# A change to a kernel

A Trainium2 kernel in Tile for eight cores. Each change is traced through the code before it is run; then its result is given, and at the end why.

## The inputs

From the reference program:

~~~python
kernel_name = 'mk_recurrent_d1_jaxref_r8_95ae8a'
~~~

The reference program's inputs, by name, type and shape, before any split over the cores:

~~~text
L0_attn_x: bfloat16 [8, 256, 512]
L0_attn_Wq_down: bfloat16 [512, 64]
L0_attn_Wq_up: bfloat16 [64, 512]
L0_attn_Wq_rope: bfloat16 [512, 8192]
L0_attn_Wkv_down: bfloat16 [512, 64]
L0_attn_Wk_up: bfloat16 [64, 512]
L0_attn_Wv_up: bfloat16 [64, 512]
L0_attn_Wk_rope: bfloat16 [512, 64]
L0_attn_Wo: bfloat16 [512, 512]
L0_ffn_w1q: bfloat16 [1376, 128]
L0_ffn_a1: bfloat16 [2, 512]
L0_ffn_b1: bfloat16 [1376, 2]
L0_ffn_w3q: bfloat16 [1376, 128]
L0_ffn_a3: bfloat16 [2, 512]
L0_ffn_b3: bfloat16 [1376, 2]
L0_ffn_w2q: bfloat16 [512, 344]
L0_ffn_a2: bfloat16 [2, 1376]
L0_ffn_b2: bfloat16 [512, 2]
~~~

## The kernel

This version passes the check below.

~~~python
import concourse.bass as bass
import concourse.tile as tile
from concourse import mybir
from concourse.libnrt import PhysicalAddress, logical_to_physical_core_id, get_dma_mask_from_physical
BF = mybir.dt.bfloat16
F32 = mybir.dt.float32
I32 = mybir.dt.int32
ALU = mybir.AluOpType
ACTF = mybir.ActivationFunctionType
GROUPS = [list(range(8))]
S, D = 256, 512
NH, HD, ROPE = 128, 4, 64
NT = 128
SCALE = 1.0 / float((HD + ROPE) ** 0.5)
QT = [128, 128, 88]
WARM = 20
SHIFT = -64.0
LO, HI = 1e-37, 1e32
def input_shard_spec():
    return {"L0_attn_x": (("core_a", "core_b", "hbm"), None, None)}
def kernel(tc, ins, outs):
    nc = tc.nc
    out = outs[0]
    x = ins["L0_attn_x"]
    w = {k: ins[k] for k in ins}
    from contextlib import ExitStack
    with ExitStack() as es:
        cst = es.enter_context(tc.tile_pool(name="cst", bufs=1))
        wrk = es.enter_context(tc.tile_pool(name="wrk", bufs=3))
        ps_s = es.enter_context(tc.tile_pool(name="ps_s", bufs=2, space=bass.MemoryType.PSUM))
        ps_p = es.enter_context(tc.tile_pool(name="ps_p", bufs=2, space=bass.MemoryType.PSUM))
        ps_o = es.enter_context(tc.tile_pool(name="ps_o", bufs=1, space=bass.MemoryType.PSUM))
        ps_m = es.enter_context(tc.tile_pool(name="ps_m", bufs=1, space=bass.MemoryType.PSUM))
        def ct(name, shape, dt=BF):
            return cst.tile(shape, dt, name=name)
        xs = ct("xs", [128, 2, D])
        wd = ct("wd", [128, 4, 2, 64])
        wkr = ct("wkr", [128, 4, 2, 64])
        wqu = ct("wqu", [128, 8, 2, 64])
        wku = ct("wku", [128, 8, 2, 64])
        wvu = ct("wvu", [128, 512])
        wr = w["L0_attn_Wq_rope"].rearrange("(k p) c -> p k c", p=128)
        wq8 = [ct(f"wq{i}", [128, 4, 1024]) for i in range(8)]
        wq = [wq8[u // 2][:, :, (u % 2) * 512:(u % 2) * 512 + 512] for u in range(16)]
        bn, apad = ct("bn", [128, 12, 128]), ct("apad", [128, D + 12 * 128])
        wn = {nm: ct("wn" + nm, [128, 4, 3, 128]) for nm in ("1", "3")}
        w2n, b2n = ct("w2n", [128, 4, 384]), ct("b2n", [128, 4, 128])
        wo = ct("wo", [128, 4, D])
        mask8, mask = ct("mask8", [128, 8]), ct("mask", [128, 8, 128])
        ident, ones = ct("ident", [128, 128]), ct("ones", [128, 128])
        um = ct("um", [128, 2], F32)
        mhalf, shift, warm = ct("mhalf", [128, 2], F32), ct("shift", [128, 1], F32), ct("warm", [128, 2], F32)
        zeros = ct("zeros", [128, 256])
        st, mv = ct("st", [128, 2, 6], F32), ct("mv", [128, 2, 2], F32)
        ve, rstd = ct("ve", [128, 2], F32), ct("rstd", [128, 2], F32)
        xn, xnT = ct("xn", [128, 2, D]), ct("xnT", [128, 4, S])
        lat = ct("lat", [128, S])
        ka, kb = ct("ka", [128, 8, S]), ct("kb", [128, 8, S])
        qc = ct("qc", [128, 8, S])
        v = ct("v", [128, 2, NH, 5])
        every = [ct(f"every{p}", [128, 8, D]) for p in range(2)]
        u2s = [ct(f"u2s{p}", [128, 128]) for p in range(2)]
        flags, mine = ct("flags", [1, 8, 16], F32), ct("mine", [1, 16], F32)
        def load_wq(u, n=1):
            nc.sync.dma_start(out=wq8[u // 2][:, :, (u % 2) * 512:(u % 2 + n) * 512], in_=wr[:, :, u * 512:(u + n) * 512])
        def loads_first():
            kp = "(k p) c -> p k c"
            nc.sync.dma_start(out=xs[:, 0, :], in_=x[0, 0:128, :])
            nc.scalar.dma_start(out=xs[:, 1, :], in_=x[0, 128:256, :])
            nc.scalar.dma_start(out=wd[:, :, 0, :], in_=w["L0_attn_Wq_down"].rearrange(kp, p=128))
            nc.sync.dma_start(out=wd[:, :, 1, :], in_=w["L0_attn_Wkv_down"].rearrange(kp, p=128))
            load_wq(0)
            for r in range(2):
                nc.scalar.dma_start(out=wqu[0:64, :, r, :], in_=w["L0_attn_Wq_up"].rearrange("l (g c) -> l g c", g=8))
            for r in range(2):
                nc.sync.dma_start(out=wkr[:, :, r, :], in_=w["L0_attn_Wk_rope"].rearrange(kp, p=128))
            for r in range(2):
                nc.sync.dma_start(out=wku[64:128, :, r, :], in_=w["L0_attn_Wk_up"].rearrange("l (g c) -> l g c", g=8))
            nc.sync.dma_start(out=wvu[64:128, :], in_=w["L0_attn_Wv_up"][:, :])
            load_wq(1)
        def loads_rest():
            load_wq(2, 2)
            load_wq(4, 2)
            load_wq(6, 2)
            bv = bn[:].rearrange("p (c t) e -> p c t e", t=3)
            for j, nm in enumerate(("1", "3")):
                src = w[f"L0_ffn_w{nm}q"].rearrange("(c r) d -> c r d", c=4)
                bsrc = w[f"L0_ffn_b{nm}"].rearrange("(c r) d -> c r d", c=4)
                for t in range(3):
                    n = QT[t]
                    nc.sync.dma_start(out=wn[nm][0:n, :, t, :], in_=src[:, t * 128:t * 128 + n, :].rearrange("c p d -> p c d"))
                    nc.sync.dma_start(out=bv[0:n, :, t, 2 * j:2 * j + 2],
                                      in_=bsrc[:, t * 128:t * 128 + n, :].rearrange("c p d -> p c d"))
                load_wq(8 + 2 * j, 2)
            nc.sync.dma_start(out=apad[0:2, 0:D], in_=w["L0_ffn_a1"][:, :])
            nc.sync.dma_start(out=apad[2:4, 0:D], in_=w["L0_ffn_a3"][:, :])
            nc.sync.dma_start(out=apad[0:2, D:].rearrange("r (c n) -> r c n", c=4)[:, :, 0:344],
                              in_=w["L0_ffn_a2"].rearrange("r (c n) -> r c n", c=4))
            load_wq(12, 2)
            nc.sync.dma_start(out=w2n[:, :, 0:344], in_=w["L0_ffn_w2q"].rearrange("(t p) r -> p t r", p=128))
            nc.sync.dma_start(out=b2n[:, :, 0:2], in_=w["L0_ffn_b2"].rearrange("(t p) r -> p t r", p=128))
            load_wq(14, 2)
            nc.sync.dma_start(out=wo[:], in_=w["L0_attn_Wo"].rearrange("(k p) c -> p k c", p=128))
        def pool_consts():
            nc.gpsimd.memset(ident[:], 1.0)
            nc.gpsimd.affine_select(out=ident[:], in_=ident[:], compare_op=ALU.is_equal, fill=0.0,
                                    base=0, pattern=[[-1, 128]], channel_multiplier=1)
            nc.gpsimd.memset(mask8[:], 1.0)
            for lo, off in ((64, 0), (0, 4)):
                m = mask8[lo:lo + 64]
                nc.gpsimd.affine_select(out=m, in_=m, compare_op=ALU.is_ge, fill=0.0,
                                        base=-off, pattern=[[-8, 8]], channel_multiplier=1)
                nc.gpsimd.affine_select(out=m, in_=m, compare_op=ALU.is_ge, fill=0.0,
                                        base=off + 3, pattern=[[8, 8]], channel_multiplier=-1)
            nc.gpsimd.tensor_copy(mask[:, 0:4], mask8[:, 0:4].unsqueeze(2).to_broadcast([128, 4, 128]))
        def pool_rest():
            nc.gpsimd.memset(v[:, :, :, 4:5], 1.0)
            for lo, hi in ((1, 2), (2, 4), (4, 6), (6, 8)):
                if lo == 2:
                    nc.gpsimd.tensor_copy(mask[:, 4:8], mask8[:, 4:8].unsqueeze(2).to_broadcast([128, 4, 128]))
                nc.gpsimd.tensor_copy(ka[0:64, lo:hi], ka[0:64, 0:1].to_broadcast([64, hi - lo, S]))
                nc.gpsimd.tensor_copy(kb[64:128, lo:hi], kb[64:128, 0:1].to_broadcast([64, hi - lo, S]))
            nc.gpsimd.memset(bn[:], 0.0)
            for nm in ("1", "3"):
                nc.gpsimd.memset(wn[nm][64:128, :, 2, :], 0.0)
            nc.gpsimd.memset(apad[:], 0.0)
            nc.gpsimd.memset(w2n[:, :, 344:384], 0.0)
            nc.gpsimd.memset(b2n[:], 0.0)
            nc.gpsimd.memset(um[:], 0.5)
            for j in range(2):
                m = um[:, j:j + 1]
                nc.gpsimd.affine_select(out=m, in_=m, compare_op=ALU.is_ge, fill=0.0,
                                        base=-2 * j, pattern=[[0, 1]], channel_multiplier=1)
                nc.gpsimd.affine_select(out=m, in_=m, compare_op=ALU.is_ge, fill=0.0,
                                        base=2 * j + 1, pattern=[[0, 1]], channel_multiplier=-1)
            for p in range(2):
                nc.gpsimd.memset(u2s[p][:], 0.0)
            fold(xf[:], [xnT[:, k, :] for k in range(4)])
            nc.gpsimd.memset(ones[:], 1.0)
            nc.gpsimd.memset(flags[:], 0.0)
            nc.gpsimd.memset(mine[:], 0.0)
            for p in range(2):
                nc.gpsimd.memset(every[p][:], 0.0)
        def k_up(lo, hi, first=False):
            pt = ps_p.tile([128, 2, S], F32, name="pp")
            for g in range(lo, hi):
                nc.tensor.matmul(pt[:, g - lo, :], lhsT=wku[:, g].rearrange("p a c -> p (a c)"), rhs=lat[:], start=True, stop=True)
            (nc.scalar.copy if first else nc.vector.tensor_copy)(ka[64:128, lo:hi, :], pt[64:128, 0:hi - lo])
            nc.scalar.copy(kb[0:64, lo:hi, :], pt[0:64, 0:hi - lo])
        def q_up(lo, hi):
            pt = ps_p.tile([128, 2, S], F32, name="pp")
            for g in range(lo, hi):
                nc.tensor.matmul(pt[:, g - lo, :], lhsT=wqu[:, g].rearrange("p a c -> p (a c)"), rhs=lat[:], start=True, stop=True)
            nc.vector.tensor_copy(qc[:, lo:hi, :], pt[:, 0:hi - lo])
        def emit_v(kt):
            pt = ps_p.tile([128, 512], F32, name="pp")
            nc.tensor.matmul(pt[:], lhsT=lat[:, kt * 128:(kt + 1) * 128], rhs=wvu[:], start=True, stop=True)
            nc.vector.tensor_copy(v[:, kt, :, 0:4], pt[:].rearrange("p (h d) -> p h d", d=4))
        wT = {nm: ct("wT" + nm, [128, 12, 128]) for nm in ("1", "3", "b")}
        bT = wT["b"]
        w2T = ct("w2T", [128, 3, D])
        aT = ct("aT", [128, 4, 128])
        a2T = ct("a2T", [128, 12, 2])
        b2T = ct("b2T", [128, D])
        def tr4(dst, srcs):
            pt = ps_m.tile([128, 4, 128], BF, name="pm")
            for i, sr in enumerate(srcs):
                nc.tensor.transpose(pt[:, i, :], sr, ident[:])
            nc.vector.tensor_copy(dst, pt[:])
        def ffn_w(nm, c):
            def src(i):
                return bn[:, i, :] if nm == "b" else wn[nm][:, i // 3, i % 3, :]
            tr4(wT[nm][:, 4 * c:4 * c + 4, :], [src(4 * c + i) for i in range(4)])
        def ffn_w2(r):
            tr4(w2T[:, r, :].rearrange("p (t c) -> p t c", t=4), [w2n[:, t, r * 128:(r + 1) * 128] for t in range(4)])
        def ffn_a2():
            pt = ps_m.tile([128, 12, 2], F32, name="pm")
            for i in range(12):
                nc.tensor.matmul(pt[:, i, :], lhsT=apad[:, D + i * 128:D + (i + 1) * 128], rhs=ident[:, 0:2], start=True, stop=True)
            nc.vector.tensor_copy(a2T[:], pt[:])
        hid = ct("hid", [128, 12, S])
        hf = ct("hf", [128, 3, S])
        xf = ct("xf", [128, S])
        uu = [ct(f"uu{j}", [128, S]) for j in range(2)]
        gate = ct("gate", [128, 2, D], F32)
        def fold(dst, a):
            t0 = wrk.tile([128, S], BF, name="xf0", bufs=1)
            t1 = wrk.tile([128, S], BF, name="xf1", bufs=1)
            nc.gpsimd.tensor_add(t0[:], a[0], a[1])
            nc.gpsimd.tensor_add(t1[:], a[2], a[3])
            nc.gpsimd.tensor_add(dst, t0[:], t1[:])
        def ffn_pre():
            pt = ps_m.tile([128, S], F32, name="pm")
            for k in range(4):
                nc.tensor.matmul(pt[:], lhsT=aT[:, k, :], rhs=xnT[:, k, :], start=k == 0, stop=k == 3)
            for j in range(2):
                nc.vector.tensor_scalar(uu[j][:], pt[:], um[:, j:j + 1], None, ALU.mult)
        def ffn_h(i):
            pt = ps_m.tile([128, 2, S], F32, name="pm")
            for j, nm in enumerate(("1", "3")):
                nc.tensor.matmul(pt[:, j, :], lhsT=wT[nm][:, i, :], rhs=xf[:], start=True, stop=False)
                nc.tensor.matmul(pt[:, j, :], lhsT=bT[:, i, :], rhs=uu[j][:], start=False, stop=True)
            th = wrk.tile([128, S], F32, name="th")
            t1 = wrk.tile([128, S], F32, name="t1")
            nc.scalar.activation(th[:], pt[:, 0, :], ACTF.Tanh, scale=0.5)
            nc.vector.scalar_tensor_tensor(t1[:], th[:], 1.0, pt[:, 0, :], ALU.add, ALU.mult)
            nc.vector.scalar_tensor_tensor(hid[:, i, :], t1[:], 0.5, pt[:, 1, :], ALU.mult, ALU.mult)
            if i >= 9:
                r = i - 9
                fold(hf[:, r, :], [hid[:, r + 3 * c, :] for c in range(4)])
        u2t = [ct(f"u2t{p}", [128, 128]) for p in range(2)]
        def ffn_u2(p):
            u2 = ps_m.tile([128, 2], F32, name="pm")
            for i in range(12):
                nc.tensor.matmul(u2[:], lhsT=hid[:, i, p * NT:(p + 1) * NT], rhs=a2T[:, i, :], start=i == 0, stop=i == 11)
            nc.vector.tensor_scalar(u2s[p][:, 0:2], u2[:], 0.5, None, ALU.mult)
        def ffn_ut(p):
            ut = ps_m.tile([128, 128], BF, name="pm")
            nc.tensor.transpose(ut[:], u2s[p][:], ident[:])
            nc.vector.tensor_copy(u2t[p][:], ut[:])
        def ffn_f(p):
            f = ps_m.tile([128, D], F32, name="pm")
            for r in range(3):
                nc.tensor.matmul(f[:], lhsT=hf[:, r, p * NT:(p + 1) * NT], rhs=w2T[:, r, :], start=r == 0, stop=False)
            nc.tensor.matmul(f[:], lhsT=u2t[p][:], rhs=b2T[:], start=False, stop=True)
            th = wrk.tile([128, D], F32, name="thf", bufs=1)
            nc.scalar.activation(th[:], f[:], ACTF.Tanh, scale=0.5)
            t1 = wrk.tile([128, D], F32, name="t1f", bufs=1)
            nc.gpsimd.tensor_scalar(t1[:], th[:], 0.5, 0.5, ALU.mult, ALU.add)
            nc.vector.tensor_tensor(out=gate[:, p, :], in0=t1[:], in1=f[:], op=ALU.mult)
        def proj_mm(p, u):
            q = slice(p * NT, (p + 1) * NT)
            pp = ps_p.tile([128, 4, NT], F32, name="pp")
            for i in range(4):
                for k in range(4):
                    nc.tensor.matmul(pp[:, i, :], lhsT=wq[u][:, k, i * 128:(i + 1) * 128], rhs=xnT[:, k, q],
                                     start=k == 0, stop=k == 3)
            return pp
        def proj_unit(p, u, pp=None):
            q = slice(p * NT, (p + 1) * NT)
            g = u // 2
            x1 = wrk.tile([128, 4, NT], BF, name="x1")
            x2 = wrk.tile([128, 4, NT], BF, name="x2")
            mb = slice((u % 2) * 4, (u % 2) * 4 + 4)
            nc.vector.tensor_tensor(out=x1[64:128], in0=qc[64:128, g, q].unsqueeze(1).to_broadcast([64, 4, NT]),
                                    in1=mask[64:128, mb, :], op=ALU.mult)
            if pp is None:
                pp = proj_mm(p, u)
            nc.vector.tensor_copy(x1[0:64], pp[0:64])
            nc.vector.tensor_tensor(out=x2[0:64], in0=qc[0:64, g, q].unsqueeze(1).to_broadcast([64, 4, NT]),
                                    in1=mask[0:64, mb, :], op=ALU.mult)
            last = p == 1 and u >= 14
            (nc.vector.tensor_copy if last else nc.scalar.copy)(x2[64:128], pp[64:128])
            return x1, x2
        def scores(p, u, s, xt):
            g = u // 2
            kk = (ka, kb)[s]
            sc = ps_s.tile([128, 2, 512], F32, name="sc")
            for kt in range(2):
                nc.tensor.matmul(sc[:, kt, :], lhsT=kk[:, g, kt * 128:(kt + 1) * 128],
                                 rhs=xt[:].rearrange("p i q -> p (i q)"), start=True, stop=True)
            pe = wrk.tile([128, 2, 4, NT], BF, name="pe")
            nc.scalar.activation(pe[:].rearrange("p k i q -> p (k i q)"), sc[:].rearrange("p k n -> p (k n)"), ACTF.Exp, scale=SCALE, bias=shift[:])
            return pe
        def av(u, s, pe, o):
            for i in range(4):
                h = 8 * u + 2 * i + s
                for kt in range(2):
                    nc.tensor.matmul(o[:, h % 32, :], lhsT=pe[:, kt, i, :], rhs=v[:, kt, h, :], start=kt == 0, stop=kt == 1)
        def fallback(p, ob):
            q = slice(p * NT, (p + 1) * NT)
            with tc.For_i(0, 8, 1) as gi:
                kas = wrk.tile([128, S], BF, name="fka", bufs=1)
                kbs = wrk.tile([128, S], BF, name="fkb", bufs=1)
                qcs = wrk.tile([128, NT], BF, name="fqc", bufs=1)
                vs = wrk.tile([128, 2, 16, 5], BF, name="fv", bufs=1)
                ws = None
                nc.vector.tensor_copy(kas[:], ka[:, bass.ds(gi, 1), :].rearrange("p a s -> p (a s)"))
                nc.vector.tensor_copy(kbs[:], kb[:, bass.ds(gi, 1), :].rearrange("p a s -> p (a s)"))
                nc.vector.tensor_copy(qcs[:], qc[:, bass.ds(gi, 1), q].rearrange("p a s -> p (a s)"))
                nc.vector.tensor_copy(vs[:], v[:, :, bass.ds(gi * 16, 16), :])
                og = wrk.tile([128, 16, 4], BF, name="fog", bufs=1)
                for n in range(8):
                    if n % 4 == 0:
                        ws = wrk.tile([128, 4, 512], BF, name="fw", bufs=1)
                        nc.sync.dma_start(out=ws[:], in_=wr[:, :, bass.ds(gi * 1024 + n * 128, 512)])
                    pp = ps_p.tile([128, NT], F32, name="pp")
                    for k in range(4):
                        nc.tensor.matmul(pp[:], lhsT=ws[:, k, (n % 4) * 128:(n % 4 + 1) * 128], rhs=xnT[:, k, q], start=k == 0, stop=k == 3)
                    for s in range(2):
                        a, b = (slice(0, 64), slice(64, 128)) if s == 0 else (slice(64, 128), slice(0, 64))
                        xt = wrk.tile([128, NT], BF, name="fx", bufs=2)
                        nc.vector.tensor_copy(xt[a], pp[a])
                        nc.vector.tensor_tensor(out=xt[b], in0=qcs[b], in1=mask[b, n, :], op=ALU.mult)
                        sc = ps_s.tile([128, S], F32, name="sc")
                        nc.tensor.matmul(sc[:], lhsT=xt[:], rhs=(kas, kbs)[s][:], start=True, stop=True)
                        mx = wrk.tile([128, 1], F32, name="fmx")
                        nc.vector.tensor_reduce(out=mx[:], in_=sc[:], axis=mybir.AxisListType.X, op=ALU.max)
                        nm = wrk.tile([128, 1], F32, name="fnm")
                        nc.vector.tensor_scalar(nm[:], mx[:], -SCALE, None, ALU.mult)
                        pr = wrk.tile([128, S], BF, name="fpr", bufs=2)
                        nc.scalar.activation(pr[:], sc[:], ACTF.Exp, scale=SCALE, bias=nm[:])
                        pt = ps_m.tile([128, 2, 128], BF, name="pm")
                        for kt in range(2):
                            nc.tensor.transpose(pt[:, kt, :], pr[:, kt * 128:(kt + 1) * 128], ident[:])
                        pT = wrk.tile([128, 2, 128], BF, name="fpT", bufs=2)
                        nc.vector.tensor_copy(pT[:], pt[:])
                        o = ps_o.tile([128, 5], F32, name="o")
                        for kt in range(2):
                            nc.tensor.matmul(o[:], lhsT=pT[:, kt, :], rhs=vs[:, kt, 2 * n + s, :], start=kt == 0, stop=kt == 1)
                        rc = wrk.tile([128, 1], F32, name="frc")
                        nc.vector.reciprocal(rc[:], o[:, 4:5])
                        nc.vector.tensor_scalar(og[:, 2 * n + s, :], o[:, 0:4], rc[:], None, ALU.mult)
                nc.vector.tensor_copy(ob[:, bass.ds(gi * 64, 64)], og[:].rearrange("p h d -> p (h d)"))
            wo_tr(p, [0, 1, 2, 3], ps_m)
            wo_all(p)
        res = [ct(f"res{p}", [128, D]) for p in range(2)]
        obs = [ct(f"ob{p}", [128, 512]) for p in range(2)]
        den = ct("den", [128, 2, NH], F32)
        oT = [ct(f"oT{p}", [128, 4, 128]) for p in range(2)]
        def wo_tr(p, ks, pool):
            pt = pool.tile([128, 4, 128], BF, name="pm" if pool is ps_m else "pp")
            for k in ks:
                nc.tensor.transpose(pt[:, k, :], obs[p][:, k * 128:(k + 1) * 128], ident[:])
            nc.vector.tensor_copy(oT[p][:, ks[0]:ks[-1] + 1, :], pt[:, ks[0]:ks[-1] + 1, :])
        def wo_mm(p, sp, ks):
            for k in ks:
                nc.tensor.matmul(sp[:], lhsT=oT[p][:, k, :], rhs=wo[:, k, :], start=k == 0, stop=k == 3)
        def wo_res(p, sp, parts=1):
            sg = wrk.tile([128, D], F32, name="sg", bufs=1)
            n = D // parts
            for i in range(parts):
                c = slice(i * n, (i + 1) * n)
                nc.vector.tensor_tensor(out=sg[:, c], in0=sp[:, c], in1=gate[:, p, c], op=ALU.mult)
                eng = nc.gpsimd if i < parts - 1 else nc.vector
                eng.tensor_tensor(out=res[p][:, c], in0=sg[:, c], in1=xs[:, p, c], op=ALU.add)
        def wo_all(p):
            sp = ps_m.tile([128, D], F32, name="pm")
            wo_mm(p, sp, range(4))
            wo_res(p, sp)
        def send(cc, p):
            sem = cc.sems[0]
            for arm in tc.SwitchCoreId([mybir.EngineType.Pool], n=128):
                rank = arm.logical % 8
                def addr(r):
                    phys = logical_to_physical_core_id(arm.logical - rank + r, arm.node_id_4)
                    return phys, PhysicalAddress.from_phys(phys, node_id=arm.node_id_4)
                p0, a0 = addr(0)
                if rank:
                    cc.remote_dma(every[p][:, rank, :], res[p][:], remote_sem=sem, pid=a0.pnc, routing_id=a0.rid,
                                  dma_engine_mask=get_dma_mask_from_physical(arm.pa.phys, p0))
                else:
                    cc.wait_entry_barrier(synchronizes=[every[p][:]])
                    inc = sum(bin(get_dma_mask_from_physical(addr(r)[0], p0)).count("1") for r in range(1, 8))
                    cc.wait_inc(sem, inc, acquire=[every[p][:]])
        def store(p):
            q = slice(p * NT, (p + 1) * NT)
            nc.scalar.dma_start(out=out[0, q, :], in_=res[p][:])
            nc.sync.dma_start(out=out[1:8, q, :].rearrange("b t d -> t b d"), in_=every[p][:, 1:8, :])
        cnt = ct("cnt", [128, 8], F32)
        def count(p, b):
            d = den[:, p, 32 * b:32 * b + 32]
            m1 = wrk.tile([128, 32], F32, name="m1")
            m2 = wrk.tile([128, 32], F32, name="m2")
            nc.vector.tensor_scalar(m1[:], d, LO, None, ALU.is_ge)
            nc.vector.scalar_tensor_tensor(m2[:], d, HI, m1[:], ALU.is_le, ALU.mult, accum_out=cnt[:, 4 * p + b:4 * p + b + 1])
        with tc.manual_schedule():
            loads_first()
            pool_consts()
            nc.vector.memset(zeros[:], 0.0)
            nc.vector.memset(mhalf[:], -0.5)
            nc.vector.memset(shift[:], SHIFT)
            nc.scalar.activation(warm[:], mhalf[:], ACTF.Exp)
            wz = ps_s.tile([128, 256], F32, name="sc")
            for i in range(WARM):
                nc.tensor.matmul(wz[:], lhsT=zeros[:, 0:128], rhs=zeros[:], start=True, stop=True)
            nc.vector.memset(wqu[64:128], 0.0)
            nc.vector.memset(wku[0:64], 0.0)
            nc.vector.memset(wvu[0:64], 0.0)
            for t in range(2):
                nc.vector.bn_stats(out=st[:, t, :], in_=xs[:, t, :])
            for t in range(2):
                nc.vector.bn_aggr(out=mv[:, t, :], in_=st[:, t, :])
            nc.vector.tensor_scalar(ve[:], mv[:, :, 1], 1e-5, None, ALU.add)
            nc.gpsimd.tensor_tensor(out=rstd[:], in0=ve[:], in1=mhalf[:], op=ALU.pow)
            for t in range(2):
                nc.vector.tensor_scalar(xn[:, t, :], xs[:, t, :], mv[:, t, 0:1], rstd[:, t:t + 1], ALU.subtract, ALU.mult)
            for t in range(2):
                pt = ps_p.tile([128, 4, 128], BF, name="pp")
                for k in range(4):
                    nc.tensor.transpose(pt[:, k, :], xn[:, t, k * 128:(k + 1) * 128], ident[:])
                (nc.vector.tensor_copy, nc.scalar.copy)[t](xnT[:, :, t * 128:(t + 1) * 128], pt[:])
            pl = ps_p.tile([128, S], F32, name="pp")
            for k in range(4):
                nc.tensor.matmul(pl[:], lhsT=wd[:, k].rearrange("p a c -> p (a c)"), rhs=xnT[:, k, :], start=k == 0, stop=k == 3)
            nc.scalar.copy(lat[:], pl[:])
            pp0 = proj_mm(0, 0)
            pk = ps_m.tile([128, S], F32, name="pm")
            for k in range(4):
                nc.tensor.matmul(pk[:], lhsT=wkr[:, k].rearrange("p a c -> p (a c)"), rhs=xnT[:, k, :], start=k == 0, stop=k == 3)
            nc.vector.tensor_copy(ka[0:64, 0, :], pk[0:64])
            nc.scalar.copy(kb[64:128, 0, :], pk[64:128])
            q_up(0, 1)
            k_up(0, 1, first=True)
            nxt = proj_unit(0, 0, pp0)
            emit_v(0)
            emit_v(1)
            pool_rest()
            loads_rest()
        def gather0():
            with tc.collective(replica_groups=GROUPS, shared_outs=[every[0][:]], sems=1, alternate_barrier_sems=True) as cc:
                send(cc, 0)
            store(0)
        bg = [lambda nm=nm, c=c: ffn_w(nm, c) for nm in ("1", "3", "b") for c in range(3)]
        bg += [lambda: tr4(aT[:], [apad[:, k * 128:(k + 1) * 128] for k in range(4)])]
        bg += [ffn_pre]
        bg += [lambda i=i: ffn_h(i) for i in range(12)]
        bg += [lambda r=r: ffn_w2(r) for r in range(3)]
        bg += [lambda: tr4(b2T[:].rearrange("p (t c) -> p t c", t=4), [b2n[:, k, :] for k in range(4)])]
        bg += [ffn_a2]
        bg += [lambda f=f, p=p: f(p) for f in (ffn_u2, ffn_ut, ffn_f) for p in range(2)]
        bg += [lambda: wo_tr(0, [0, 1, 2, 3], ps_m), lambda: wo_all(0), gather0]
        last = ExitStack()
        cc1 = None
        o = None
        k_up(1, 2)
        q_up(1, 2)
        for n in range(32):
            p, u = n // 16, n % 16
            if u % 4 == 0:
                o = ps_o.tile([128, 32, 5], F32, name="o")
            if n in (2, 5, 9):
                g = {2: 2, 5: 4, 9: 6}[n]
                k_up(g, g + 2)
                q_up(g, g + 2)
            xt = nxt
            for s in range(2):
                pe = scores(p, u, s, xt[s])
                if s == 0 and n < 31:
                    nxt = proj_unit((n + 1) // 16, (n + 1) % 16)
                av(u, s, pe, o)
                if n >= 6 and bg:
                    bg.pop(0)()
            if u % 4 == 3:
                b = u // 4
                d = den[:, p, 32 * b:32 * b + 32]
                nc.vector.reciprocal(d, o[:, :, 4])
                nc.vector.tensor_tensor(out=obs[p][:, 128 * b:128 * b + 128].rearrange("p (h d) -> p h d", d=4),
                                        in0=o[:, :, 0:4], in1=d.unsqueeze(2).to_broadcast([128, 32, 4]), op=ALU.mult)
                if n < 31:
                    count(p, b)
                    if p == 1:
                        wo_tr(1, [b], ps_m)
            if n == 29:
                assert not bg
                cc1 = last.enter_context(tc.collective(replica_groups=GROUPS, shared_outs=[every[1][:], flags[:]], sems=2,
                                                       alternate_barrier_sems=True))
        sp = ps_m.tile([128, D], F32, name="pm")
        wo_mm(1, sp, range(3))
        wo_tr(1, [3], ps_p)
        wo_mm(1, sp, [3])
        wo_res(1, sp, 2)
        send(cc1, 1)
        count(1, 3)
        cs = ct("cs", [128, 1], F32)
        nc.vector.tensor_reduce(out=cs[:], in_=cnt[:], axis=mybir.AxisListType.X, op=ALU.add)
        cb = ct("cb", [128, 1])
        nc.vector.tensor_copy(cb[:], cs[:])
        cp = ps_m.tile([128, 1], F32, name="pm")
        nc.tensor.matmul(cp[:], lhsT=ones[:], rhs=cb[:], start=True, stop=True)
        nc.vector.tensor_copy(mine[:, 0:1], cp[0:1, :])
        inc = cc1.remote_dma_broadcast_einops(flags[:], mine[:], remote_sem=cc1.sems[1], repeat="R p f -> S p R f")
        cc1.wait_inc(cc1.sems[1], inc, acquire=[flags[:]])
        last.close()
        store(1)
        tot = ct("tot", [1, 1], F32)
        nc.vector.tensor_reduce(out=tot[:], in_=flags[:].rearrange("p r f -> p (r f)"), axis=mybir.AxisListType.X, op=ALU.add)
        ci = ct("ci", [1, 1], I32)
        nc.vector.tensor_copy(ci[:], tot[:])
        good = nc.values_load(ci[0:1, 0:1], min_val=0, max_val=8 * 256 * 128)
        with tc.If(good < 8 * 256 * 128):
            for p in range(2):
                fallback(p, obs[p])
                with tc.collective(replica_groups=GROUPS, shared_outs=[every[p][:]], sems=1) as cc:
                    inc = cc.remote_dma_broadcast_einops(every[p][:], res[p][:], remote_sem=cc.sems[0], repeat="R p f -> S p R f")
                    cc.wait_inc(cc.sems[0], inc, acquire=[every[p][:]])
                nc.sync.dma_start(out=out[:, p * NT:(p + 1) * NT, :].rearrange("b t d -> t b d"), in_=every[p][:])
~~~

## The check

Each version is built for the chip and then run in the instruction-level simulator with its race detector on. The run must end, and the outputs must be finite and agree with the reference within bounds. A version can fail by a data race, a semaphore race, a deadlock, NaN or inf, wrong values, a read of memory that it has not written, or a refusal by the build. The simulator fills memory that was never written with NaN and refuses most reads of bytes that still belong to an earlier tile. Tile gives a tile its slot at its first write; tiles of one tag take their slots in the order in which the code first writes them, while other ready work may be reordered; a deadlock over slots is found when the kernel is built.

## Change 1, to the kernel above

~~~diff
--- before.py
+++ after.py
@@ -14,8 +14,7 @@
 SCALE = 1.0 / float((HD + ROPE) ** 0.5)
 QT = [128, 128, 88]
 WARM = 20
-SHIFT = -64.0
-LO, HI = 1e-37, 1e32
+LO, HI = 1e-30, 1e20
 def input_shard_spec():
     return {"L0_attn_x": (("core_a", "core_b", "hbm"), None, None)}
 def kernel(tc, ins, outs):
@@ -36,46 +35,45 @@
         xs = ct("xs", [128, 2, D])
         wd = ct("wd", [128, 4, 2, 64])
         wkr = ct("wkr", [128, 4, 2, 64])
-        wqu = ct("wqu", [128, 8, 2, 64])
-        wku = ct("wku", [128, 8, 2, 64])
+        wqu = ct("wqu", [128, 4, 128])
+        wku = ct("wku", [128, 4, 128])
         wvu = ct("wvu", [128, 512])
         wr = w["L0_attn_Wq_rope"].rearrange("(k p) c -> p k c", p=128)
-        wq8 = [ct(f"wq{i}", [128, 4, 1024]) for i in range(8)]
-        wq = [wq8[u // 2][:, :, (u % 2) * 512:(u % 2) * 512 + 512] for u in range(16)]
+        wq8 = [ct(f"wq{i}", [128, 4, 2, 512]) for i in range(8)]
         bn, apad = ct("bn", [128, 12, 128]), ct("apad", [128, D + 12 * 128])
         wn = {nm: ct("wn" + nm, [128, 4, 3, 128]) for nm in ("1", "3")}
         w2n, b2n = ct("w2n", [128, 4, 384]), ct("b2n", [128, 4, 128])
         wo = ct("wo", [128, 4, D])
-        mask8, mask = ct("mask8", [128, 8]), ct("mask", [128, 8, 128])
+        mask16, mask = ct("mask16", [128, 16]), ct("mask", [128, 16, 128])
         ident, ones = ct("ident", [128, 128]), ct("ones", [128, 128])
         um = ct("um", [128, 2], F32)
-        mhalf, shift, warm = ct("mhalf", [128, 2], F32), ct("shift", [128, 1], F32), ct("warm", [128, 2], F32)
+        mhalf, warm = ct("mhalf", [128, 2], F32), ct("warm", [128, 2], F32)
         zeros = ct("zeros", [128, 256])
         st, mv = ct("st", [128, 2, 6], F32), ct("mv", [128, 2, 2], F32)
         ve, rstd = ct("ve", [128, 2], F32), ct("rstd", [128, 2], F32)
         xn, xnT = ct("xn", [128, 2, D]), ct("xnT", [128, 4, S])
         lat = ct("lat", [128, S])
-        ka, kb = ct("ka", [128, 8, S]), ct("kb", [128, 8, S])
-        qc = ct("qc", [128, 8, S])
+        ka, kb = ct("ka", [128, 4, S]), ct("kb", [128, 4, S])
+        qc = ct("qc", [128, 4, S])
         v = ct("v", [128, 2, NH, 5])
         every = [ct(f"every{p}", [128, 8, D]) for p in range(2)]
         u2s = [ct(f"u2s{p}", [128, 128]) for p in range(2)]
         flags, mine = ct("flags", [1, 8, 16], F32), ct("mine", [1, 16], F32)
         def load_wq(u, n=1):
-            nc.sync.dma_start(out=wq8[u // 2][:, :, (u % 2) * 512:(u % 2 + n) * 512], in_=wr[:, :, u * 512:(u + n) * 512])
+            for half in range(2):
+                c = (u // 4) * 2048 + (1 - half) * 1024 + (u % 4) * 256
+                nc.sync.dma_start(out=wq8[u // 2][:, :, half, (u % 2) * 256:(u % 2 + n) * 256], in_=wr[:, :, c:c + n * 256])
         def loads_first():
             kp = "(k p) c -> p k c"
             nc.sync.dma_start(out=xs[:, 0, :], in_=x[0, 0:128, :])
             nc.scalar.dma_start(out=xs[:, 1, :], in_=x[0, 128:256, :])
             nc.scalar.dma_start(out=wd[:, :, 0, :], in_=w["L0_attn_Wq_down"].rearrange(kp, p=128))
             nc.sync.dma_start(out=wd[:, :, 1, :], in_=w["L0_attn_Wkv_down"].rearrange(kp, p=128))
+            nc.scalar.dma_start(out=wqu[0:64], in_=w["L0_attn_Wq_up"].rearrange("l (g c) -> l g c", g=4))
             load_wq(0)
-            for r in range(2):
-                nc.scalar.dma_start(out=wqu[0:64, :, r, :], in_=w["L0_attn_Wq_up"].rearrange("l (g c) -> l g c", g=8))
+            nc.scalar.dma_start(out=wku[64:128], in_=w["L0_attn_Wk_up"].rearrange("l (g c) -> l g c", g=4))
             for r in range(2):
                 nc.sync.dma_start(out=wkr[:, :, r, :], in_=w["L0_attn_Wk_rope"].rearrange(kp, p=128))
-            for r in range(2):
-                nc.sync.dma_start(out=wku[64:128, :, r, :], in_=w["L0_attn_Wk_up"].rearrange("l (g c) -> l g c", g=8))
             nc.sync.dma_start(out=wvu[64:128, :], in_=w["L0_attn_Wv_up"][:, :])
             load_wq(1)
         def loads_rest():
@@ -105,21 +103,24 @@
             nc.gpsimd.memset(ident[:], 1.0)
             nc.gpsimd.affine_select(out=ident[:], in_=ident[:], compare_op=ALU.is_equal, fill=0.0,
                                     base=0, pattern=[[-1, 128]], channel_multiplier=1)
-            nc.gpsimd.memset(mask8[:], 1.0)
-            for lo, off in ((64, 0), (0, 4)):
-                m = mask8[lo:lo + 64]
+            nc.gpsimd.memset(mask16[:], 1.0)
+            for lo in (0, 64):
+                m = mask16[lo:lo + 64]
                 nc.gpsimd.affine_select(out=m, in_=m, compare_op=ALU.is_ge, fill=0.0,
-                                        base=-off, pattern=[[-8, 8]], channel_multiplier=1)
+                                        base=0, pattern=[[-4, 16]], channel_multiplier=1)
                 nc.gpsimd.affine_select(out=m, in_=m, compare_op=ALU.is_ge, fill=0.0,
-                                        base=off + 3, pattern=[[8, 8]], channel_multiplier=-1)
-            nc.gpsimd.tensor_copy(mask[:, 0:4], mask8[:, 0:4].unsqueeze(2).to_broadcast([128, 4, 128]))
+                                        base=3, pattern=[[4, 16]], channel_multiplier=-1)
+            fill_mask(0)
+        def fill_mask(m):
+            c = slice(4 * m, 4 * m + 4)
+            nc.gpsimd.tensor_copy(mask[:, c], mask16[:, c].unsqueeze(2).to_broadcast([128, 4, 128]))
         def pool_rest():
             nc.gpsimd.memset(v[:, :, :, 4:5], 1.0)
-            for lo, hi in ((1, 2), (2, 4), (4, 6), (6, 8)):
-                if lo == 2:
-                    nc.gpsimd.tensor_copy(mask[:, 4:8], mask8[:, 4:8].unsqueeze(2).to_broadcast([128, 4, 128]))
-                nc.gpsimd.tensor_copy(ka[0:64, lo:hi], ka[0:64, 0:1].to_broadcast([64, hi - lo, S]))
-                nc.gpsimd.tensor_copy(kb[64:128, lo:hi], kb[64:128, 0:1].to_broadcast([64, hi - lo, S]))
+            for m in range(1, 4):
+                fill_mask(m)
+            for g in range(1, 4):
+                nc.gpsimd.tensor_copy(ka[0:64, g], ka[0:64, 0])
+                nc.gpsimd.tensor_copy(kb[64:128, g], kb[64:128, 0])
             nc.gpsimd.memset(bn[:], 0.0)
             for nm in ("1", "3"):
                 nc.gpsimd.memset(wn[nm][64:128, :, 2, :], 0.0)
@@ -141,16 +142,16 @@
             nc.gpsimd.memset(mine[:], 0.0)
             for p in range(2):
                 nc.gpsimd.memset(every[p][:], 0.0)
-        def k_up(lo, hi, first=False):
+        def k_up(lo, hi):
             pt = ps_p.tile([128, 2, S], F32, name="pp")
             for g in range(lo, hi):
-                nc.tensor.matmul(pt[:, g - lo, :], lhsT=wku[:, g].rearrange("p a c -> p (a c)"), rhs=lat[:], start=True, stop=True)
-            (nc.scalar.copy if first else nc.vector.tensor_copy)(ka[64:128, lo:hi, :], pt[64:128, 0:hi - lo])
+                nc.tensor.matmul(pt[:, g - lo, :], lhsT=wku[:, g], rhs=lat[:], start=True, stop=True)
+            nc.scalar.copy(ka[64:128, lo:hi, :], pt[64:128, 0:hi - lo])
             nc.scalar.copy(kb[0:64, lo:hi, :], pt[0:64, 0:hi - lo])
         def q_up(lo, hi):
             pt = ps_p.tile([128, 2, S], F32, name="pp")
             for g in range(lo, hi):
-                nc.tensor.matmul(pt[:, g - lo, :], lhsT=wqu[:, g].rearrange("p a c -> p (a c)"), rhs=lat[:], start=True, stop=True)
+                nc.tensor.matmul(pt[:, g - lo, :], lhsT=wqu[:, g], rhs=lat[:], start=True, stop=True)
             nc.vector.tensor_copy(qc[:, lo:hi, :], pt[:, 0:hi - lo])
         def emit_v(kt):
             pt = ps_p.tile([128, 512], F32, name="pp")
@@ -228,67 +229,69 @@
             t1 = wrk.tile([128, D], F32, name="t1f", bufs=1)
             nc.gpsimd.tensor_scalar(t1[:], th[:], 0.5, 0.5, ALU.mult, ALU.add)
             nc.vector.tensor_tensor(out=gate[:, p, :], in0=t1[:], in1=f[:], op=ALU.mult)
-        def proj_mm(p, u):
+        def wq_pair(u, k, i):
+            return wq8[u // 2][:, k, :, (u % 2) * 256 + i * 64:(u % 2) * 256 + i * 64 + 64]
+        def proj_mm(p, u, pp, pairs):
             q = slice(p * NT, (p + 1) * NT)
-            pp = ps_p.tile([128, 4, NT], F32, name="pp")
-            for i in range(4):
+            for i in pairs:
                 for k in range(4):
-                    nc.tensor.matmul(pp[:, i, :], lhsT=wq[u][:, k, i * 128:(i + 1) * 128], rhs=xnT[:, k, q],
-                                     start=k == 0, stop=k == 3)
-            return pp
-        def proj_unit(p, u, pp=None):
+                    nc.tensor.matmul(pp[:, i, :], lhsT=wq_pair(u, k, i), rhs=xnT[:, k, q], start=k == 0, stop=k == 3)
+        def new_pp():
+            return ps_p.tile([128, 4, NT], F32, name="pp")
+        def query(p, u, pp):
             q = slice(p * NT, (p + 1) * NT)
-            g = u // 2
             x1 = wrk.tile([128, 4, NT], BF, name="x1")
             x2 = wrk.tile([128, 4, NT], BF, name="x2")
-            mb = slice((u % 2) * 4, (u % 2) * 4 + 4)
-            nc.vector.tensor_tensor(out=x1[64:128], in0=qc[64:128, g, q].unsqueeze(1).to_broadcast([64, 4, NT]),
-                                    in1=mask[64:128, mb, :], op=ALU.mult)
-            if pp is None:
-                pp = proj_mm(p, u)
+            m = slice((u % 4) * 4, (u % 4) * 4 + 4)
+            last = p == 1 and u >= 14
             nc.vector.tensor_copy(x1[0:64], pp[0:64])
-            nc.vector.tensor_tensor(out=x2[0:64], in0=qc[0:64, g, q].unsqueeze(1).to_broadcast([64, 4, NT]),
-                                    in1=mask[0:64, mb, :], op=ALU.mult)
-            last = p == 1 and u >= 14
+            nc.vector.tensor_tensor(out=x1[64:128], in0=qc[64:128, u // 4, q].unsqueeze(1).to_broadcast([64, 4, NT]),
+                                    in1=mask[64:128, m, :], op=ALU.mult)
+            nc.vector.tensor_tensor(out=x2[0:64], in0=qc[0:64, u // 4, q].unsqueeze(1).to_broadcast([64, 4, NT]),
+                                    in1=mask[0:64, m, :], op=ALU.mult)
             (nc.vector.tensor_copy if last else nc.scalar.copy)(x2[64:128], pp[64:128])
             return x1, x2
+        def head(u, s, i):
+            return 32 * (u // 4) + (16 if s == 0 else 0) + 4 * (u % 4) + i
         def scores(p, u, s, xt):
-            g = u // 2
+            g = u // 4
             kk = (ka, kb)[s]
             sc = ps_s.tile([128, 2, 512], F32, name="sc")
             for kt in range(2):
                 nc.tensor.matmul(sc[:, kt, :], lhsT=kk[:, g, kt * 128:(kt + 1) * 128],
                                  rhs=xt[:].rearrange("p i q -> p (i q)"), start=True, stop=True)
             pe = wrk.tile([128, 2, 4, NT], BF, name="pe")
-            nc.scalar.activation(pe[:].rearrange("p k i q -> p (k i q)"), sc[:].rearrange("p k n -> p (k n)"), ACTF.Exp, scale=SCALE, bias=shift[:])
+            nc.scalar.activation(pe[:].rearrange("p k i q -> p (k i q)"), sc[:].rearrange("p k n -> p (k n)"), ACTF.Exp, scale=SCALE)
             return pe
         def av(u, s, pe, o):
             for i in range(4):
-                h = 8 * u + 2 * i + s
+                h = head(u, s, i)
                 for kt in range(2):
                     nc.tensor.matmul(o[:, h % 32, :], lhsT=pe[:, kt, i, :], rhs=v[:, kt, h, :], start=kt == 0, stop=kt == 1)
         def fallback(p, ob):
             q = slice(p * NT, (p + 1) * NT)
-            with tc.For_i(0, 8, 1) as gi:
+            with tc.For_i(0, 4, 1) as gi:
                 kas = wrk.tile([128, S], BF, name="fka", bufs=1)
                 kbs = wrk.tile([128, S], BF, name="fkb", bufs=1)
                 qcs = wrk.tile([128, NT], BF, name="fqc", bufs=1)
-                vs = wrk.tile([128, 2, 16, 5], BF, name="fv", bufs=1)
-                ws = None
+                vs = wrk.tile([128, 2, 32, 5], BF, name="fv", bufs=1)
                 nc.vector.tensor_copy(kas[:], ka[:, bass.ds(gi, 1), :].rearrange("p a s -> p (a s)"))
                 nc.vector.tensor_copy(kbs[:], kb[:, bass.ds(gi, 1), :].rearrange("p a s -> p (a s)"))
                 nc.vector.tensor_copy(qcs[:], qc[:, bass.ds(gi, 1), q].rearrange("p a s -> p (a s)"))
-                nc.vector.tensor_copy(vs[:], v[:, :, bass.ds(gi * 16, 16), :])
-                og = wrk.tile([128, 16, 4], BF, name="fog", bufs=1)
-                for n in range(8):
+                nc.vector.tensor_copy(vs[:], v[:, :, bass.ds(gi * 32, 32), :])
+                og = wrk.tile([128, 32, 4], BF, name="fog", bufs=1)
+                ws = None
+                for n in range(16):
                     if n % 4 == 0:
-                        ws = wrk.tile([128, 4, 512], BF, name="fw", bufs=1)
-                        nc.sync.dma_start(out=ws[:], in_=wr[:, :, bass.ds(gi * 1024 + n * 128, 512)])
+                        ws = wrk.tile([128, 4, 2, 256], BF, name="fw", bufs=1)
+                        for half in range(2):
+                            nc.sync.dma_start(out=ws[:, :, half], in_=wr[:, :, bass.ds(gi * 2048 + (1 - half) * 1024 + n * 64, 256)])
                     pp = ps_p.tile([128, NT], F32, name="pp")
                     for k in range(4):
-                        nc.tensor.matmul(pp[:], lhsT=ws[:, k, (n % 4) * 128:(n % 4 + 1) * 128], rhs=xnT[:, k, q], start=k == 0, stop=k == 3)
+                        nc.tensor.matmul(pp[:], lhsT=ws[:, k, :, (n % 4) * 64:(n % 4 + 1) * 64], rhs=xnT[:, k, q], start=k == 0, stop=k == 3)
                     for s in range(2):
                         a, b = (slice(0, 64), slice(64, 128)) if s == 0 else (slice(64, 128), slice(0, 64))
+                        hh = n + (16 if s == 0 else 0)
                         xt = wrk.tile([128, NT], BF, name="fx", bufs=2)
                         nc.vector.tensor_copy(xt[a], pp[a])
                         nc.vector.tensor_tensor(out=xt[b], in0=qcs[b], in1=mask[b, n, :], op=ALU.mult)
@@ -307,11 +310,11 @@
                         nc.vector.tensor_copy(pT[:], pt[:])
                         o = ps_o.tile([128, 5], F32, name="o")
                         for kt in range(2):
-                            nc.tensor.matmul(o[:], lhsT=pT[:, kt, :], rhs=vs[:, kt, 2 * n + s, :], start=kt == 0, stop=kt == 1)
+                            nc.tensor.matmul(o[:], lhsT=pT[:, kt, :], rhs=vs[:, kt, hh, :], start=kt == 0, stop=kt == 1)
                         rc = wrk.tile([128, 1], F32, name="frc")
                         nc.vector.reciprocal(rc[:], o[:, 4:5])
-                        nc.vector.tensor_scalar(og[:, 2 * n + s, :], o[:, 0:4], rc[:], None, ALU.mult)
-                nc.vector.tensor_copy(ob[:, bass.ds(gi * 64, 64)], og[:].rearrange("p h d -> p (h d)"))
+                        nc.vector.tensor_scalar(og[:, hh, :], o[:, 0:4], rc[:], None, ALU.mult)
+                nc.vector.tensor_copy(ob[:, bass.ds(gi * 128, 128)], og[:].rearrange("p h d -> p (h d)"))
             wo_tr(p, [0, 1, 2, 3], ps_m)
             wo_all(p)
         res = [ct(f"res{p}", [128, D]) for p in range(2)]
@@ -369,7 +372,6 @@
             pool_consts()
             nc.vector.memset(zeros[:], 0.0)
             nc.vector.memset(mhalf[:], -0.5)
-            nc.vector.memset(shift[:], SHIFT)
             nc.scalar.activation(warm[:], mhalf[:], ACTF.Exp)
             wz = ps_s.tile([128, 256], F32, name="sc")
             for i in range(WARM):
@@ -379,32 +381,31 @@
             nc.vector.memset(wvu[0:64], 0.0)
             for t in range(2):
                 nc.vector.bn_stats(out=st[:, t, :], in_=xs[:, t, :])
-            for t in range(2):
                 nc.vector.bn_aggr(out=mv[:, t, :], in_=st[:, t, :])
-            nc.vector.tensor_scalar(ve[:], mv[:, :, 1], 1e-5, None, ALU.add)
-            nc.gpsimd.tensor_tensor(out=rstd[:], in0=ve[:], in1=mhalf[:], op=ALU.pow)
+                nc.vector.tensor_scalar(ve[:, t:t + 1], mv[:, t, 1:2], 1e-5, None, ALU.add)
+                nc.gpsimd.tensor_tensor(out=rstd[:, t:t + 1], in0=ve[:, t:t + 1], in1=mhalf[:, t:t + 1], op=ALU.pow)
             for t in range(2):
                 nc.vector.tensor_scalar(xn[:, t, :], xs[:, t, :], mv[:, t, 0:1], rstd[:, t:t + 1], ALU.subtract, ALU.mult)
             for t in range(2):
                 pt = ps_p.tile([128, 4, 128], BF, name="pp")
                 for k in range(4):
                     nc.tensor.transpose(pt[:, k, :], xn[:, t, k * 128:(k + 1) * 128], ident[:])
-                (nc.vector.tensor_copy, nc.scalar.copy)[t](xnT[:, :, t * 128:(t + 1) * 128], pt[:])
-            pl = ps_p.tile([128, S], F32, name="pp")
+                (nc.scalar.copy, nc.vector.tensor_copy)[t](xnT[:, :, t * 128:(t + 1) * 128], pt[:])
+            pp0 = new_pp()
+            proj_mm(0, 0, pp0, (0, 1))
+            pl = ps_m.tile([128, S], F32, name="pm")
             for k in range(4):
                 nc.tensor.matmul(pl[:], lhsT=wd[:, k].rearrange("p a c -> p (a c)"), rhs=xnT[:, k, :], start=k == 0, stop=k == 3)
             nc.scalar.copy(lat[:], pl[:])
-            pp0 = proj_mm(0, 0)
-            pk = ps_m.tile([128, S], F32, name="pm")
+            proj_mm(0, 0, pp0, (2, 3))
+            q_up(0, 1)
+            pk = ps_s.tile([128, S], F32, name="sc")
             for k in range(4):
                 nc.tensor.matmul(pk[:], lhsT=wkr[:, k].rearrange("p a c -> p (a c)"), rhs=xnT[:, k, :], start=k == 0, stop=k == 3)
-            nc.vector.tensor_copy(ka[0:64, 0, :], pk[0:64])
+            x00 = query(0, 0, pp0)
+            nc.scalar.copy(ka[0:64, 0, :], pk[0:64])
             nc.scalar.copy(kb[64:128, 0, :], pk[64:128])
-            q_up(0, 1)
-            k_up(0, 1, first=True)
-            nxt = proj_unit(0, 0, pp0)
-            emit_v(0)
-            emit_v(1)
+            k_up(0, 1)
             pool_rest()
             loads_rest()
         def gather0():
@@ -423,43 +424,72 @@
         last = ExitStack()
         cc1 = None
         o = None
-        k_up(1, 2)
-        q_up(1, 2)
-        for n in range(32):
+        NU = 32
+        pro = tc.manual_schedule(engines={mybir.EngineType.PE})
+        pro.__enter__()
+        xt = {0: x00}
+        pes = {}
+        def proj_half(n, half):
+            if n >= NU:
+                return
+            if half == 0:
+                pes["pp"] = new_pp()
+            proj_mm(n // 16, n % 16, pes["pp"], (2 * half, 2 * half + 1))
+            if half == 1:
+                xt[n] = query(n // 16, n % 16, pes["pp"])
+        def finish_set(n):
+            p, b = n // 16, n % 16 // 4
+            d = den[:, p, 32 * b:32 * b + 32]
+            nc.vector.reciprocal(d, o[:, :, 4])
+            nc.vector.tensor_tensor(out=obs[p][:, 128 * b:128 * b + 128].rearrange("p (h d) -> p h d", d=4),
+                                    in0=o[:, :, 0:4], in1=d.unsqueeze(2).to_broadcast([128, 32, 4]), op=ALU.mult)
+            if n < NU - 1:
+                count(p, b)
+                if p == 1:
+                    bg.append(lambda: wo_tr(1, [b], ps_m))
+        for n in range(NU):
             p, u = n // 16, n % 16
-            if u % 4 == 0:
+            xa, xb = xt.pop(n)
+            pa = scores(p, u, 0, xa)
+            if n == 0:
+                proj_half(1, 0)
+                proj_half(1, 1)
+                emit_v(0)
+            if n:
+                av((n - 1) % 16, 1, pb, o)
+                if n % 4 == 0:
+                    finish_set(n - 1)
+            if n % 4 == 0:
                 o = ps_o.tile([128, 32, 5], F32, name="o")
-            if n in (2, 5, 9):
-                g = {2: 2, 5: 4, 9: 6}[n]
-                k_up(g, g + 2)
-                q_up(g, g + 2)
-            xt = nxt
-            for s in range(2):
-                pe = scores(p, u, s, xt[s])
-                if s == 0 and n < 31:
-                    nxt = proj_unit((n + 1) // 16, (n + 1) % 16)
-                av(u, s, pe, o)
-                if n >= 6 and bg:
+            proj_half(n + 2, 0)
+            pb = scores(p, u, 1, xb)
+            if n == 0:
+                emit_v(1)
+            av(u, 0, pa, o)
+            proj_half(n + 2, 1)
+            if n == 0:
+                k_up(1, 2)
+                q_up(1, 2)
+            if n == 3:
+                k_up(2, 4)
+                q_up(2, 4)
+            if n >= 6:
+                for _ in range(2):
+                    if bg:
+                        bg.pop(0)()
+            if n == 29:
+                while bg:
                     bg.pop(0)()
-            if u % 4 == 3:
-                b = u // 4
-                d = den[:, p, 32 * b:32 * b + 32]
-                nc.vector.reciprocal(d, o[:, :, 4])
-                nc.vector.tensor_tensor(out=obs[p][:, 128 * b:128 * b + 128].rearrange("p (h d) -> p h d", d=4),
-                                        in0=o[:, :, 0:4], in1=d.unsqueeze(2).to_broadcast([128, 32, 4]), op=ALU.mult)
-                if n < 31:
-                    count(p, b)
-                    if p == 1:
-                        wo_tr(1, [b], ps_m)
-            if n == 29:
-                assert not bg
                 cc1 = last.enter_context(tc.collective(replica_groups=GROUPS, shared_outs=[every[1][:], flags[:]], sems=2,
                                                        alternate_barrier_sems=True))
+        av(15, 1, pb, o)
+        finish_set(NU - 1)
         sp = ps_m.tile([128, D], F32, name="pm")
         wo_mm(1, sp, range(3))
         wo_tr(1, [3], ps_p)
         wo_mm(1, sp, [3])
         wo_res(1, sp, 2)
+        pro.__exit__(None, None, None)
         send(cc1, 1)
         count(1, 3)
         cs = ct("cs", [128, 1], F32)
~~~

### Trace

1. Hunks, in order.
- Constants: `SHIFT` goes; `LO, HI` become 1e-30, 1e20.
- Tiles: `wqu`, `wku` become [128,4,128]; `wq8` [128,4,2,512]; `mask16`/`mask` 16 wide; `ka`, `kb`, `qc` have 4 groups.
- `load_wq`: two DMAs, one per half. `loads_first`: single `wqu` and `wku` loads.
- `pool_consts`, `fill_mask`, `pool_rest`: mask pattern and copies of the rope keys.
- `k_up`, `q_up`: no repeat; both key copies on ScalarE.
- `proj_mm`/`wq_pair`/`query`/`head`/`scores`/`av`: new pairing of heads; no bias.
- `fallback`: 4 groups, 16 pairs each.
- Prologue: `pl` in tag `pm`, `pk` in tag `sc`, pp0 in two halves.
- Main loop: PE in manual order, projection two units ahead, `av` of s=1 one unit late, two background pops per unit.

2. Does the head pairing stay consistent? Take u=5, so g=1, u%4=1. `c = (u // 4) * 2048 + (1 - half) * 1024 + (u % 4) * 256` gives 2048+1024+256=3328 for half 0, which is head 52 (64 columns each), and 2304 for half 1, head 36. In `wq_pair`, half 0 supplies stationary columns 0–63, hence pp rows 0–63. `head(5,0,0)` = 32+16+4 = 52; `head(5,1,0)` = 36. They agree. For u=15, half 0 starts at 6144+1024+768=7936, head 124, and `head(15,0,3)` = 127. The last column used is 8191, inside the 128 heads.

3. Do the no-rope rows match? `wku[:, g]` has 128 columns, 32 heads of 4, so pt rows 64–127 are heads 16–31 of the group and go to `ka[64:128]`, read for s=0. Rows 0–63 are heads 0–15 and go to `kb[0:64]`, read for s=1. The mask conditions r−4j≥0 and 3−r+4j≥0 keep j=r//4 relative to `lo`, for both halves. For u=5 the mask columns are 4..7, so j=4 selects rows 16–19 of a half: head 16+4=20 in the group for s=0, which is 52 overall. This is right.

4. First writes of the new names. `wqu[64:128]` and `wku[0:64]` are memset by the unchanged VectorE lines, the other halves loaded. `mask[:, 0:4]` is filled in `pool_consts` before `query(0, 0, pp0)`; columns 4..15 in `pool_rest`, before `query` for unit 1. `ka[0:64, 1:4]` are filled in `pool_rest` from group 0, which the prologue writes just before. The one pending candidate is `qc` by group: `query(4)` is called at n=2 and `q_up(1, 2)` ran at n=0; `query(8)` at n=6 and `q_up(2, 4)` at n=3. Scores at n=4 and n=8 find the no-rope rows of `ka`/`kb` groups 1 and 2 written by `k_up(1, 2)` at n=0 and `k_up(2, 4)` at n=3. Nothing unwritten is read.

5. PSUM banks. `pp` is 4·128·4 = 2 KiB, two slots: 2 banks. `sc` is 4 KiB, two slots: 4 banks. `o` and `pm` take one each; the sum is 8. `pk` (1 KiB) fits a `sc` slot. Each matmul output stays within one bank. pp0 is written as four groups, each closed before the next opens; the Trainium skill on PSUM says a first matmul clears written-bits and leaves data, so pairs 0 and 1 survive the start of pairs 2 and 3.

6. Can the PE order deadlock over `pp`? Prologue: two transposes, pp0, q_up, k_up. pp0 takes the slot freed by the first evacuation, q_up the other, and k_up needs q_up's copy, which precedes `query`. Loop n=0: scores, unit 1 both halves, `emit_v(0)`, then unit 2's pp half filled, then `emit_v(1)`. Unit 2 holds one slot; `emit_v(1)` needs the other, freed by the copy of `emit_v(0)`, which needs no later PE work. `k_up(1, 2)` and `q_up(1, 2)` follow after unit 2's `query`. At n=3, unit 5 is complete before `k_up(2, 4)`. In a middle trip only one pp is open. No cycle.

7. Slots of x1, x2 and pe, three each. At n=0, units 0, 1, 2 fill three; unit 3's write at n=1 reuses unit 0, whose two scores are already on PE. For pe, in unit n the live ones are pb(n−1) and pa(n), then pb(n) after `av((n - 1) % 16, 1, pb, o)` is issued. The slot pb(n) needs is pa(n−1), consumed in unit n−1. Closed.

8. Is `o` mixed across sets? At n=4 the late `av` for unit 3 writes the old `o`, `finish_set(3)` reads it, and only then does `o = ps_o.tile(...)` appear; its first write, `av(4, 0, ...)`, waits on VectorE reading the old one. `finish_set` reads `o` when called, so it sees the old tile. The last set goes through `av(15, 1, pb, o)` and `finish_set(NU - 1)`.

9. Background count: 9+1+1+12+3+1+1+6+3 = 37. Two per unit from n=6: `wo_tr(0)` is item 35, popped at n=20, corrected by counting: (35−1)//2 = 17, so n=23. `obs[0]` is finished at n=16. `gather0`, item 37, goes at n=24. The `wo_tr(1, [b])` closures are appended at n=20, 24, 28, each with its own `b`; the one from n=28 pops at once at n=28. `wo_mm(1, sp, range(3))` therefore finds oT blocks 0–2. `wo_tr(1, [3], ps_p)` uses tag pp while `sp` holds pm.

10. The lost shift. `den` holds reciprocals, so accepted sums run from 1e-20 to 1e30. Exp without bias gives sums near 256 for small scores. Should a score exceed the range, the count falls below 8·256·128 and `fallback`, with a row maximum, rewrites all of out. The inputs' magnitude is not printed. `cnt` still gets all eight columns: seven in `finish_set`, one in `count(1, 3)`.

11. Fallback: n=0,4,8,12 load 256 columns per half at `gi * 2048 + (1 - half) * 1024 + n * 64`; for gi=3, n=12, half 0 that ends at 8192. `hh` = n+16 for s=0, n for s=1, matching step 2; `ob` takes 128 columns per group. Consistent.

12. Operand legality. `wq_pair` is a [128,2,64] stationary operand with steps 512 and 1. The Trainium skill on SBUF describes operands as a start address plus step/count pairs, partitions from dim 0 alone, so the form is encodable; whether the builder's matmul checks object to it is not printed. The per-column `pow` on GpSimd touches SBUF only. SBUF use falls: three 4 KiB tiles halve while mask grows 2 KiB.

13. Scopes. `pro` opens before `cc1` and closes before `last.close()`, so they overlap without nesting. `manual_schedule`'s code is not shown; PE work is the only part it pins. `send(cc1, 1)` comes after its exit.

14. Weighing: no fault follows from the printed lines. The residual risks are the overlapping scopes, the two-part stationary operand and the unshifted exp. The riskiest new access is the late `av` into `o`, closed by `finish_set(n - 1)` standing before the new `o`. The forecast is a pass.

Verdict before the run: it passes the check (chance of passing: 80 in 100).

### Result

The version was refused by the build.

~~~text
AssertionError: matmul: the stationary operand (lhsT) lowers to [[4096, 128], [512, 2], [1, 64]], which must be a [K, M] pattern with exactly one free dimension (got 3 dims including the partition dim); slice or rearrange lhsT so its free dims merge (the compiler back end: "RHS AP can only have one free dimension")
~~~

## Trying a fix

Step 12 found the `wq_pair` form encodable but left the builder's view open; the run shows that it objects. In the message, `[4096, 128]` is the partition dim of `wq8`, 4·2·512 elements per row. `[512, 2]` is the step between halves and `[1, 64]` the columns of one head. Halves lie 512 apart, so 2 and 64 cannot merge. The reshaped `wq8` set this off. The fallback's `ws[:, k, :, ...]` has the same slip with a step of 256. Each pair needs its two 64-column blocks adjacent. The loads can place them so: a tile of [4, 8, 128] keeps 4096 elements. Splitting each matmul would also do, but would double the projection matmuls. Loading one `k` at a time keeps each side's pattern within three dims, like the loads of `wd`.

~~~diff
--- before.py
+++ after.py
@@ -40,5 +40,5 @@
         wvu = ct("wvu", [128, 512])
         wr = w["L0_attn_Wq_rope"].rearrange("(k p) c -> p k c", p=128)
-        wq8 = [ct(f"wq{i}", [128, 4, 2, 512]) for i in range(8)]
+        wq8 = [ct(f"wq{i}", [128, 4, 8, 128]) for i in range(8)]
         bn, apad = ct("bn", [128, 12, 128]), ct("apad", [128, D + 12 * 128])
         wn = {nm: ct("wn" + nm, [128, 4, 3, 128]) for nm in ("1", "3")}
@@ -63,5 +63,7 @@
             for half in range(2):
                 c = (u // 4) * 2048 + (1 - half) * 1024 + (u % 4) * 256
-                nc.sync.dma_start(out=wq8[u // 2][:, :, half, (u % 2) * 256:(u % 2 + n) * 256], in_=wr[:, :, c:c + n * 256])
+                for k in range(4):
+                    nc.sync.dma_start(out=wq8[u // 2][:, k, (u % 2) * 4:(u % 2 + n) * 4, half * 64:half * 64 + 64],
+                                      in_=wr[:, k, c:c + n * 256].rearrange("p (j e) -> p j e", e=64))
         def loads_first():
             kp = "(k p) c -> p k c"
@@ -231,5 +233,5 @@
             nc.vector.tensor_tensor(out=gate[:, p, :], in0=t1[:], in1=f[:], op=ALU.mult)
         def wq_pair(u, k, i):
-            return wq8[u // 2][:, k, :, (u % 2) * 256 + i * 64:(u % 2) * 256 + i * 64 + 64]
+            return wq8[u // 2][:, k, (u % 2) * 4 + i, :]
         def proj_mm(p, u, pp, pairs):
             q = slice(p * NT, (p + 1) * NT)
@@ -284,10 +286,12 @@
                 for n in range(16):
                     if n % 4 == 0:
-                        ws = wrk.tile([128, 4, 2, 256], BF, name="fw", bufs=1)
+                        ws = wrk.tile([128, 4, 4, 128], BF, name="fw", bufs=1)
                         for half in range(2):
-                            nc.sync.dma_start(out=ws[:, :, half], in_=wr[:, :, bass.ds(gi * 2048 + (1 - half) * 1024 + n * 64, 256)])
+                            for k in range(4):
+                                nc.sync.dma_start(out=ws[:, k, :, half * 64:half * 64 + 64],
+                                                  in_=wr[:, k, bass.ds(gi * 2048 + (1 - half) * 1024 + n * 64, 256)].rearrange("p (j e) -> p j e", e=64))
                     pp = ps_p.tile([128, NT], F32, name="pp")
                     for k in range(4):
-                        nc.tensor.matmul(pp[:], lhsT=ws[:, k, :, (n % 4) * 64:(n % 4 + 1) * 64], rhs=xnT[:, k, q], start=k == 0, stop=k == 3)
+                        nc.tensor.matmul(pp[:], lhsT=ws[:, k, n % 4, :], rhs=xnT[:, k, q], start=k == 0, stop=k == 3)
                     for s in range(2):
                         a, b = (slice(0, 64), slice(64, 128)) if s == 0 else (slice(64, 128), slice(0, 64))
~~~

Both stationary slices become 128 adjacent columns, so one free dim remains; half 0 still fills rows 0 to 63, and the head numbers stand. Tile sizes are unchanged. Each load call now issues eight DMAs in place of two, in 128-byte runs. The build stopped at the first projection, so a later fault may be hidden: the crossing scopes `pro` and `cc1`, or the split of a source with a register offset in the fallback. A pass is somewhat likelier than not. Chance of passing: 66 in 100.

The patched version passed the check.

The run confirms that operands of 128 adjacent columns pass the builder, and that the head pairing gives right values with them. It was not run on a chip. The patch cures the fault and keeps the pairing; it gives up two DMAs per load call for eight with shorter runs. The crossing scopes did no harm in the check. The fallback was built, but the result does not show that its branch ran.

## Why change 1 failed

The rule comes from the message: a stationary operand, the DoubleRow modes apart, is a [K, M] pattern with exactly one free dimension after merging. Two free dims, both longer than 1, merge only where the outer step equals the inner length times the inner step. Before the change, `wq[u][:, k, i * 128:(i + 1) * 128]` took contiguous columns, and `rearrange("p a c -> p (a c)")` was written where two dims did merge.

On a chip. The build refuses this version, so no program exists and nothing reaches a chip.

On a chip. The build refuses this version, so no program exists and nothing reaches a chip.

The trace in hindsight. Step 12 went wrong. It found the operand, then called it "encodable" from the SBUF page's general operand form and left the builder's check open. A general encoding does not show what one operand of one instruction may be. The printed code gave a hint: every `lhsT` of the passing kernel has one free dim after merging, and `wkr`, `wd`, `wku` and `wqu` are merged explicitly before use. Step 14 listed the operand as a residual risk but still forecast a pass. Step 11 called the fallback consistent without looking at its `ws` operand.

Step 9 first gave n=20, then n=23; item 35 is popped at 6 + 17 = 23, as corrected.

The patched version keeps the head pairing of steps 2 and 3, the main loop and its slot pattern, and it passed, which agrees with those steps and showed no second fault. The crossing scopes of step 13 are unchanged in it as well.

To carry over. When a change reshapes or re-slices a tile that feeds `lhsT`, write out the lowered step/count pairs and check that, the DoubleRow modes apart, all free dims merge into one; a legal general access pattern is not enough for the stationary operand.
